# Deeper input and residual buffers, and earlier attention-output loads, in the stage between attention and the experts

A Trainium2 kernel in raw Bass, reviewed for correctness before it was run.

## The reference

~~~python
import numpy as np
import jax
import jax.numpy as jnp
def _softmax(x, axis=-1):
    return jax.nn.softmax(x, axis=axis)
def _gelu(x):
    return jax.nn.gelu(x, approximate=True)
def _silu(x):
    return jax.nn.silu(x)
def _sigmoid(x):
    return jax.nn.sigmoid(x)
def _layernorm(x, axis=-1, eps=1e-05):
    m = jnp.mean(x, axis=axis, keepdims=True)
    v = jnp.var(x, axis=axis, keepdims=True)
    return (x - m) / jnp.sqrt(v + eps)
def _scatter_add(tgt, idx, src, axis=0):
    return tgt.at[idx].add(src)
def _segment_sum(src, seg, n):
    return jax.ops.segment_sum(src, seg, n)
kernel_name = 'mk_cond_seq_d1_seqx_r4_e9ce3f'
def setup_inputs(seed: int=0):
    np.random.seed(seed)
    _w = jnp.asarray
    def _rec_inputs():
        import jax
        import jax.numpy as jnp
        _rk = jax.random.key(seed)
        x = 1.648e-05 + 1 * jax.random.normal(jax.random.fold_in(_rk, 1), (2, 1024, 288), jnp.float32)
        _lenS = 1024 - jax.random.randint(jax.random.fold_in(_rk, 7), (2,), 0, max(1, 1024 // 4) + 1, jnp.int32)
        _lenS2 = 1024 - jax.random.randint(jax.random.fold_in(_rk, 8), (2,), 0, max(1, 1024 // 4) + 1, jnp.int32)
        cond_1152 = 0.00914911 + 1.00357 * jax.random.normal(jax.random.fold_in(_rk, 11), (2, 288), jnp.float32)
        return (x, cond_1152)
    x, cond_1152 = _rec_inputs()
    def _L0_cond_setup():
        import jax, jax.numpy as jnp
        import numpy as np
        NUM_HEADS = 16
        NUM_EXPERTS = 4
        TOP_K = 2
        LN_EPS = 1e-06
        def _ln(h):
            mu = jnp.mean(h, axis=-1, keepdims=True)
            var = jnp.var(h, axis=-1, keepdims=True)
            return (h - mu) * jax.lax.rsqrt(var + LN_EPS)
        def _modulate(h, shift, scale):
            return h * (1.0 + scale[:, None, :]) + shift[:, None, :]
        key = jax.random.key(seed)
        ks = jax.random.split(key, 12)
        B, N, C = (8, 256, 288)
        H = 4 * C
        E = NUM_EXPERTS
        s = 0.02
        return {'x': jax.random.normal(ks[0], (B, N, C), jnp.float32), 'c': jax.random.normal(ks[1], (B, C), jnp.float32), 'w_adaln': jax.random.normal(ks[2], (C, 6 * C), jnp.float32) * s, 'b_adaln': jnp.zeros((6 * C,), jnp.float32), 'w_qkv': jax.random.normal(ks[3], (C, 3 * C), jnp.float32) * s, 'b_qkv': jnp.zeros((3 * C,), jnp.float32), 'w_proj': jax.random.normal(ks[4], (C, C), jnp.float32) * s, 'b_proj': jnp.zeros((C,), jnp.float32), 'w_gate': jax.random.normal(ks[5], (C, E), jnp.float32) * s, 'w1': jax.random.normal(ks[6], (E, C, H), jnp.float32) * s, 'b1': jnp.zeros((E, H), jnp.float32), 'w2': jax.random.normal(ks[7], (E, H, C), jnp.float32) * s, 'b2': jnp.zeros((E, C), jnp.float32)}
    _L0_cond_all = _L0_cond_setup()
    _L0_cond_in = {k: v for k, v in _L0_cond_all.items() if k in ('w_adaln', 'b_adaln', 'w_qkv', 'b_qkv', 'w_proj', 'b_proj', 'w_gate', 'w1', 'b1', 'w2', 'b2')}
    del _L0_cond_all
    return {'x': x, 'cond_1152': cond_1152, 'L0_cond_w_adaln': _L0_cond_in['w_adaln'], 'L0_cond_b_adaln': _L0_cond_in['b_adaln'], 'L0_cond_w_qkv': _L0_cond_in['w_qkv'], 'L0_cond_b_qkv': _L0_cond_in['b_qkv'], 'L0_cond_w_proj': _L0_cond_in['w_proj'], 'L0_cond_b_proj': _L0_cond_in['b_proj'], 'L0_cond_w_gate': _L0_cond_in['w_gate'], 'L0_cond_w1': _L0_cond_in['w1'], 'L0_cond_b1': _L0_cond_in['b1'], 'L0_cond_w2': _L0_cond_in['w2'], 'L0_cond_b2': _L0_cond_in['b2']}
def reference(x, cond_1152, L0_cond_w_adaln, L0_cond_b_adaln, L0_cond_w_qkv, L0_cond_b_qkv, L0_cond_w_proj, L0_cond_b_proj, L0_cond_w_gate, L0_cond_w1, L0_cond_b1, L0_cond_w2, L0_cond_b2):
    import jax
    import jax.numpy as jnp
    def _L0_cond_ref(x, c, w_adaln, b_adaln, w_qkv, b_qkv, w_proj, b_proj, w_gate, w1, b1, w2, b2):
        import jax, jax.numpy as jnp
        import numpy as np
        NUM_HEADS = 16
        NUM_EXPERTS = 4
        TOP_K = 2
        LN_EPS = 1e-06
        def _ln(h):
            mu = jnp.mean(h, axis=-1, keepdims=True)
            var = jnp.var(h, axis=-1, keepdims=True)
            return (h - mu) * jax.lax.rsqrt(var + LN_EPS)
        def _modulate(h, shift, scale):
            return h * (1.0 + scale[:, None, :]) + shift[:, None, :]
        B, N, C = x.shape
        nh = NUM_HEADS
        hd = C // nh
        mod = jax.nn.silu(c) @ w_adaln + b_adaln
        sh_msa, sc_msa, g_msa, sh_mlp, sc_mlp, g_mlp = jnp.split(mod, 6, axis=-1)
        h = _modulate(_ln(x), sh_msa, sc_msa)
        qkv = (h @ w_qkv + b_qkv).reshape(B, N, 3, nh, hd).transpose(2, 0, 3, 1, 4)
        q, k, v = (qkv[0], qkv[1], qkv[2])
        attn = jax.nn.softmax(jnp.einsum('bhqd,bhkd->bhqk', q, k) * hd ** (-0.5), axis=-1)
        o = jnp.einsum('bhqk,bhkd->bhqd', attn, v).transpose(0, 2, 1, 3).reshape(B, N, C)
        o = o @ w_proj + b_proj
        x = x + g_msa[:, None, :] * o
        xn = _modulate(_ln(x), sh_mlp, sc_mlp)
        xf = xn.reshape(-1, C)
        gate_logits = xf @ w_gate
        topk_logits, topk_idx = jax.lax.top_k(gate_logits, TOP_K)
        gates = jax.nn.softmax(topk_logits, axis=-1)
        cw = jnp.sum(jax.nn.one_hot(topk_idx, NUM_EXPERTS, dtype=xf.dtype) * gates[..., None], axis=1)
        hmid = jax.nn.gelu(jnp.einsum('tc,ech->eth', xf, w1) + b1[:, None, :], approximate=True)
        eo = jnp.einsum('eth,ehc->etc', hmid, w2) + b2[:, None, :]
        moe = jnp.einsum('te,etc->tc', cw, eo).reshape(B, N, C)
        return x + g_mlp[:, None, :] * moe
    x = _L0_cond_ref(x, cond_1152, L0_cond_w_adaln, L0_cond_b_adaln, L0_cond_w_qkv, L0_cond_b_qkv, L0_cond_w_proj, L0_cond_b_proj, L0_cond_w_gate, L0_cond_w1, L0_cond_b1, L0_cond_w2, L0_cond_b2)
    return x
_drawn_inputs = setup_inputs
def setup_inputs(seed=0):
    import zlib
    import numpy as np
    out = dict(_drawn_inputs(seed))
    spreads = {'L0_cond_b_adaln': (0.0, 0.428),
     'L0_cond_b_qkv': (0.0, 0.8),
     'L0_cond_b_proj': (0.0, 0.339),
     'L0_cond_b1': (0.0, 0.8),
     'L0_cond_b2': (0.0, 0.525)}
    factors = {'L0_cond_w_qkv': 8.0,
     'L0_cond_w_proj': 5.351,
     'L0_cond_w_gate': 2.874,
     'L0_cond_w1': 2.695}
    for name, (base, spread) in spreads.items():
        noise = np.random.default_rng([zlib.crc32(name.encode()), seed]).standard_normal(out[name].shape)
        drawn = base * np.exp(spread * noise) if base else spread * noise
        out[name] = jnp.asarray(drawn.astype(out[name].dtype))
    for name, factor in factors.items():
        out[name] = (out[name] * factor).astype(out[name].dtype)
    return out
~~~

## The kernel before

This version passed the check below.

Parts that the change does not touch are left out, as marked.

~~~python
from contextlib import ExitStack
import concourse.bass as bass
from concourse import mybir
ALU = mybir.AluOpType
ACT = mybir.ActivationFunctionType
AX = mybir.AxisListType
F32 = mybir.dt.float32
F32R = mybir.dt.float32r
P = 128
B, N, C = 2, 1024, 288
T = B * N
NT = T // P
NH, HD = 16, 18
HP = 32
HA = HD + 1
GH = 4
NG = NH // GH
GG = B * NG
GC = GH * HD
HALF = N // 2
KT = N // P
QT = HALF // P
MOD = 6 * C
NE, H = 4, 1152
HT = H // P
CH = 512
NCH = T // CH
TCH = CH // P
EXPERT_WORDS = (3 + 2) * H + 2 * HT * C
REM = C - 2 * P
LN_EPS = 1e-6
SCALE = HD ** -0.5
SH_MSA, SC_MSA = 0, C
G_MSA, SH_MLP, SC_MLP, G_MLP = 0, C, 2 * C, 3 * C
PRODUCTS = [(0, 0, 0, 0), (0, 1, 0, 1), (0, 2, 0, 2), (0, 0, 1, 0), (0, 1, 1, 1), (1, 0, 0, 0), (1, 1, 0, 1)]
def f32(ap):
    return ap.bitcast(F32)
def split_weights(eng, hi, lo, raw, done):
    n = done[1]
    eng.tensor_copy(hi, raw).then_inc(done[0], 1)
    eng.wait_ge(done[0], n + 1)
    eng.tensor_tensor(lo, raw[:, 0:2], f32(hi[:, 0:2]), ALU.subtract).then_inc(done[0], 1)
    for i, q in enumerate((1, 3)):
        s = slice(q * HP, q * HP + REM)
        eng.wait_ge(done[0], n + 2 + i)
        eng.tensor_tensor(hi[s, 2], raw[s, 2], f32(hi[s, 2]), ALU.subtract).then_inc(done[0], 1)
    eng.wait_ge(done[0], n + 4)
def load_rows(eng, dst, w, sem):
    eng.dma_start(dst[:, 0:2], w[0:2 * P].rearrange("(k p) n -> p k n", p=P)).then_inc(sem, 16)
    for q in range(4):
        eng.dma_start(dst[q * HP:q * HP + REM, 2], w[2 * P:C]).then_inc(sem, 16)
LOADS = 5
def rounds(*stages, extra=None):
    for r in range(NT + max(d for d, _ in stages)):
        for d, stage in stages:
            if 0 <= r - d < NT:
                stage(r - d)
        if extra:
            extra(r)
def build_kernel(nc, x, cond, w_adaln, b_adaln, w_qkv, b_qkv, w_proj, b_proj, w_gate, w1, b1, w2, b2, out):
    outer = ExitStack()
    def sb(stack, name, shape, dt=F32):
        return stack.enter_context(nc.sbuf_tensor(name, shape, dt))
    def pb(stack, name, shape, dt=F32):
        return stack.enter_context(nc.psum_tensor(name, shape, dt))
    def sem(stack, name):
        return stack.enter_context(nc.semaphore(name))
    o_dram = nc.dram_tensor("o_scratch", (B, 2, P, QT, C), F32, kind="Internal").ap()
    xt = x.rearrange("b (t p) c -> p (b t) c", p=P)
    ot = out.rearrange("b (t p) c -> p (b t) c", p=P)
    outer.enter_context(nc.allow_non_contiguous_dma(reason="biases and the condition are laid out by column"))
    with outer:
        stretch = sb(outer, "stretch", [P, max(5 * T, EXPERT_WORDS)], F32R)
        x_hi = stretch[:, 0:3 * T].rearrange("p (k t) -> p k t", k=3)
        x_lo = stretch[:, 3 * T:5 * T].rearrange("p (k t) -> p k t", k=2)
        late = LateWeights(nc, sb, sem, outer, w_proj, b_proj, w_gate, w1, b1, w2, stretch)
        mod_late = sb(outer, "mod_late", [P, B, 4 * C])
        ident = sb(outer, "ident", [P, P])
        half_neg = sb(outer, "half_neg", [P, NT])
        setup_and_attention = ExitStack()
        with setup_and_attention:
            v_aug = sb(setup_and_attention, "v_aug", [P, NT, NH, HA])
            wqk = (sb(setup_and_attention, "wqk_raw", [P, 3, 2, GC]),
                   sb(setup_and_attention, "wqk_hi", [P, 3, 2, GH, HP], F32R),
                   sb(setup_and_attention, "wqk_lo", [P, 2, 2, GH, HP], F32R),
                   sb(setup_and_attention, "bqk", [P, GG, 2]),
                   sem(setup_and_attention, "w_ld"), sem(setup_and_attention, "w_split"),
                   sem(setup_and_attention, "bias_ld"))
            parts = sb(setup_and_attention, "parts", [P, 4, 2, HALF], F32R)
            late.stage_in(parts)
            setup(nc, sb, pb, sem, xt, cond, w_adaln, b_adaln, w_qkv, b_qkv, x_hi, x_lo, mod_late, ident, half_neg, v_aug,
                  wqk)
            attention(nc, sb, pb, sem, w_qkv, x_hi, x_lo, ident, v_aug, wqk, parts, o_dram, late)
        experts(nc, sb, pb, sem, xt, ot, o_dram, b2, mod_late, ident, half_neg, late)
def split_tiles(flat, hi_tiles, lo_tiles, n, at):
    mid, end = at + hi_tiles * n, at + (hi_tiles + lo_tiles) * n
    return (flat[:, at:mid].rearrange("p (k n) -> p k n", k=hi_tiles),
            flat[:, mid:end].rearrange("p (k n) -> p k n", k=lo_tiles))
class LateWeights:
    PIECE = 3 * P
    PIECES = 6
    def __init__(self, nc, sb, sem, outer, w_proj, b_proj, w_gate, w1, b1, w2, stretch):
        self.nc, self.w_proj, self.b_proj, self.w_gate, self.w1, self.b1, self.w2 = \
            nc, w_proj, b_proj, w_gate, w1, b1, w2
        self.wp_hi = sb(outer, "wp_hi", [P, 3, C], F32R)
        self.wp_lo = sb(outer, "wp_lo", [P, 2, C], F32R)
        self.wg_hi = sb(outer, "wg_hi", [P, 3, NE], F32R)
        self.wg_lo = sb(outer, "wg_lo", [P, 2, NE], F32R)
        self.bp_raw = sb(outer, "bp_raw", [2 * HP, C])
        self.bp = sb(outer, "bp", [2 * HP, C], F32R)
        self.ones = sb(outer, "ones", [2 * HP, P], F32R)
        self.b1c = sb(outer, "b1c", [P, NE, HT])
        self.b1_ld = sem(outer, "b1_ld")
        self.bp_zero = sem(outer, "bp_zero")
        self.bp_ld = sem(outer, "bp_ld")
        self.bp_ok = sem(outer, "bp_ok")
        self.wp_ld = sem(outer, "wp_ld")
        self.wg_ld = sem(outer, "wg_ld")
        self.wp_ok = sem(outer, "wp_ok")
# ... lines 120 to 177 left out
    def split_piece(self, pool, e, i):
# ... lines 179 to 186 left out
        pool.wait_ge(self.piece_ld[i % 2], 16 * (loads[2] * e + loads[i // 2]))
        nc.gpsimd.tensor_copy(hi, raw).then_inc(self.piece_hi, 1)
        pool.wait_ge(self.piece_hi, self.PIECES * e + i + 1)
        if i >= 3:
            nc.gpsimd.tensor_tensor(lo, raw, f32(hi), ALU.subtract).then_inc(self.piece_ok, 1)
            return
        steps = 6 * e + 2 * i
        nc.gpsimd.tensor_tensor(lo, raw[:, 0:2], f32(hi[:, 0:2]), ALU.subtract).then_inc(self.piece_step, 1)
        pool.wait_ge(self.piece_step, steps + 1)
        nc.gpsimd.tensor_tensor(hi[HP:2 * HP, 2], raw[HP:2 * HP, 2], f32(hi[HP:2 * HP, 2]), ALU.subtract)\
          .then_inc(self.piece_step, 1)
        pool.wait_ge(self.piece_step, steps + 2)
        nc.gpsimd.tensor_tensor(hi[3 * HP:P, 2], raw[3 * HP:P, 2], f32(hi[3 * HP:P, 2]), ALU.subtract)\
          .then_inc(self.piece_ok, 1)
        pool.wait_ge(self.piece_ok, self.PIECES * e + i + 1)
# ... lines 202 to 223 left out
def setup(nc, sb, pb, sem, xt, cond, w_adaln, b_adaln, w_qkv, b_qkv, x_hi, x_lo, mod_late, ident, half_neg, v_aug,
          wqk):
    ctx = ExitStack()
    KC, KN = 96, 3
    wqk_raw, wqk_hi, wqk_lo, bqk, w_ld, _, bias_ld = wqk
    with ctx:
        mod_early = sb(ctx, "mod_early", [P, B, 2 * C])
        x_in = sb(ctx, "x_in", [P, NT, C])
        cond_t = sb(ctx, "cond_t", [KC, KN, B])
        sig = sb(ctx, "sig", [KC, KN, B])
# ... lines 234 to 239 left out
        wv_lo = sb(ctx, "wv_lo", [P, 2, C], F32R)
        stats = sb(ctx, "stats", [P, NT, 6])
        mv = sb(ctx, "mv", [P, NT, 2])
        veps = sb(ctx, "veps", [P, NT])
        rstd = sb(ctx, "rstd", [P, NT])
# ... lines 245 to 264 left out
        scale_ok = sem(ctx, "scale_ok")
        stat_ok = sem(ctx, "stat_ok")
        mv_ok = sem(ctx, "mv_ok")
        veps_ok = sem(ctx, "veps_ok")
# ... lines 269 to 279 left out
        MOD_BLOCKS = [(b, j) for b in range(B) for j in (1, 0)] + [(b, j) for b in range(B) for j in range(2, 6)]
        EARLY = 2 * C
        block = ctx.enter_context(nc.Block())
        @block.sync
        def _(sp):
            for b in range(B):
                sp.dma_start(cond_t[:, :, b], cond[b].rearrange("(k p) -> p k", p=KC)).then_inc(cond_ld, 16)
            for part, cols in enumerate((slice(0, EARLY), slice(EARLY, MOD))):
# ... lines 288 to 291 left out
                if part == 0:
                    for i in range(0, NT, 4):
                        sp.dma_start(x_in[:, i:i + 4], xt[:, i:i + 4]).then_inc(x_ld[i // 4], 16)
            load_group_weights(sp, w_qkv, wqk_raw, w_ld, 0)
            sp.wait_ge(bias_zero, 2)
            for h in range(GH):
                for a in range(2):
                    for b in range(B):
                        sp.dma_start(bqk[h * HP:h * HP + HD, b * NG:(b + 1) * NG, a],
                                     b_qkv[a * C:(a + 1) * C].rearrange("(g h d) -> h d g", h=GH, d=HD)[h])\
                          .then_inc(bias_ld, 16)
        @block.gpsimd
        def _(pool):
            nc.gpsimd.memset(ident[:], 0.0).then_inc(const_ok, 1)
            nc.gpsimd.memset(half_neg[:], -0.5).then_inc(const_ok, 1)
            pool.wait_ge(const_ok, 2)
            nc.gpsimd.affine_select(out=ident[:], in_=ident[:], compare_op=ALU.not_equal, fill=1.0, base=0,
                                    pattern=[[-1, P]], channel_multiplier=1).then_inc(const_ok, 1)
            pool.wait_ge(wv_ld, 16 * LOADS)
            split_weights(pool, wv_hi[:], wv_lo[:], wv_raw[:], (wv_ok, 0))
            nc.gpsimd.memset(bqk[:, :, 0], 0.0).then_inc(bias_zero, 1)
            nc.gpsimd.memset(bqk[:, :, 1], 1.0).then_inc(bias_zero, 1)
            nc.gpsimd.memset(f32(wqk_hi[:]), 0.0).then_inc(bias_zero, 1)
            nc.gpsimd.memset(f32(wqk_lo[:]), 0.0).then_inc(bias_zero, 1)
            for b in range(B):
                s = slice(b * KT, (b + 1) * KT)
                pool.wait_ge(veps_ok, b + 1)
                nc.gpsimd.tensor_tensor(rstd[:, s], veps[:, s], half_neg[:, s], ALU.pow).then_inc(rstd_ok, 1)
            def add_shift(t):
                pool.wait_ge(xm_ok, t + 1)
                if t >= 4:
                    pool.wait_ge(t_ok, t - 3)
                nc.gpsimd.tensor_tensor(h[:, t % 4, 0:C], xm[:, t % 2], mod_early[:, t // KT, SH_MSA:SH_MSA + C],
                                        ALU.add).then_inc(h_ok, 1)
            rounds((2, add_shift))
            pool.wait_ge(bias_zero, 4)
            split_group_weights(pool, wqk, 0)
        @block.scalar
        def _(act):
# ... lines 331 to 335 left out
            def normalise(t):
                act.wait_ge(shift_ok, 2 * (t // KT) + 2)
                if t >= 2:
                    act.wait_ge(xm_ok, t - 1)
                nc.scalar.activation(xn[:, t % 2], x_in[:, t], ACT.Identity, scale=rstd[:, t:t + 1],
                                     bias=shift[:, t:t + 1]).then_inc(xn_ok, 1)
            def remainder(t):
# ... lines 343 to 345 left out
            def high_part(t):
                act.wait_ge(t_ok, t + 1)
                nc.scalar.copy(x_hi[:, :, t * P:(t + 1) * P], t_ps[t % 3][:]).then_inc(hi_ok, 1)
            rounds((5, high_part), (3, remainder), (0, normalise))
        @block.vector
        def _(dve):
            nc.vector.memset(silu_b[KC:KC + 1, KN - 1], 1.0).then_inc(silu_ok, 1)
            nc.vector.memset(v_aug[:, :, :, HD:HA], 1.0)
            dve.wait_ge(exp_ok, 1)
            nc.vector.tensor_scalar(sig[:], sig[:], 1.0, None, ALU.add).then_inc(silu_step, 1)
            dve.wait_ge(silu_step, 1)
            nc.vector.reciprocal(sig[:], sig[:]).then_inc(silu_step, 1)
# ... lines 358 to 363 left out
            def moments(b):
                for t in range(b * KT, (b + 1) * KT):
                    dve.wait_ge(x_ld[t // 4], 16)
                    nc.vector.bn_stats(stats[:, t], x_in[:, t]).then_inc(stat_ok, 1)
                for t in range(b * KT, (b + 1) * KT):
                    dve.wait_ge(stat_ok, t + 1)
                    nc.vector.bn_aggr(mv[:, t], stats[:, t]).then_inc(mv_ok, 1)
                s = slice(b * KT, (b + 1) * KT)
                dve.wait_ge(mv_ok, (b + 1) * KT)
                nc.vector.tensor_scalar(veps[:, s], mv[:, s, 1], LN_EPS, None, ALU.add).then_inc(veps_ok, 1)
            def shifts(b):
                s = slice(b * KT, (b + 1) * KT)
                dve.wait_ge(rstd_ok, b + 1)
                nc.vector.tensor_tensor(shift[:, s], mv[:, s, 0], rstd[:, s], ALU.mult).then_inc(shift_ok, 1)
                dve.wait_ge(shift_ok, 2 * b + 1)
                nc.vector.tensor_scalar(shift[:, s], shift[:, s], -1.0, None, ALU.mult).then_inc(shift_ok, 1)
            def modulation(i):
                b, j = MOD_BLOCKS[i]
                dve.wait_ge(mod_mm, i + 1)
                dst = mod_early[:, b, j * C:(j + 1) * C] if j < 2 else mod_late[:, b, (j - 2) * C:(j - 1) * C]
                nc.vector.tensor_scalar(dst, mod_ps[i % 3][:, 0:C], 1.0 if j in (1, 4) else 0.0, None, ALU.add)\
                  .then_inc(mod_ok, 1)
            moments(0)
# ... lines 387 to 405 left out
            def values(t):
                dve.wait_ge(v_mm, t + 1)
                nc.vector.tensor_tensor(v_aug[:, t, :, 0:HD], v_ps[t % 2][:, 0:C].rearrange("p (h d) -> p h d", d=HD),
                                        bv[:].rearrange("p (h d) -> p h d", d=HD), ALU.add).then_inc(v_ok, 1)
            def late_modulation(r):
                if 2 * B + r < len(MOD_BLOCKS):
                    modulation(2 * B + r)
            rounds((8, values), (6, low_parts), (1, scale), extra=late_modulation)
        @block.tensor
        def _(pe):
# ... lines 416 to 446 left out
            def late_modulation(r):
                if 2 * B + r < len(MOD_BLOCKS):
                    modulation(2 * B + r)
            rounds((7, values), (4, transposes), extra=late_modulation)
STEPS = 2 * KT
MAXIMA = GH * QT
LATE = 4
WIDE = 3
AHEAD = 24
# ... lines 456 to 477 left out
def attention(nc, sb, pb, sem, w_qkv, x_hi, x_lo, ident, v_aug, wqk, parts, o_dram, late):
    ctx = ExitStack()
    with ctx:
        wqk_raw, wqk_hi, wqk_lo, bqk, w_ld, w_split, bias_ld = wqk
        proj_f = sb(ctx, "proj_f", [P, 2, HALF])
        Q_LO, Q_HI, K_HI, K_LO = range(4)
        rows_dram = nc.dram_tensor("rows_scratch", (GG, 2, 2, GH * QT, P), F32, kind="Internal").ap()
# ... lines 485 to 529 left out
        def _(sp):
# ... lines 531 to 545 left out
            def load_rows_of_max(g, half):
# ... lines 547 to 551 left out
                for part, q in enumerate((0, 2)):
                    sp.dma_start(f32(stack[s][q * HP + HD:q * HP + HA, :, 0, half]),
                                 rows_dram[g, half, part].rearrange("(a h t) n -> a h (t n)", a=1, h=GH))\
                      .then_inc(rows_ld[half], 16)
            def store(g, half):
                n = 2 * g + half
                sp.wait_ge(out_ok, n + 1)
# ... lines 559 to 565 left out
            for g in range(GG):
# ... lines 567 to 570 left out
                else:
                    load_rows_of_max(g, 1)
                    store(g - 1, 1)
                if g == 2:
                    late.load_biases(sp)
# ... lines 576 to 584 left out
                if g + 1 < GG:
                    load_rows_of_max(g + 1, 0)
                store(g, 0)
                if g == GG - 2:
                    for i in (2, 3):
                        late.load_piece(sp, 0, i)
                load_w(g + 3)
            store(GG - 1, 1)
            for half in range(2):
                sp.wait_ge(out_st[half], 16 * GG)
        @block.gpsimd
        def _(pool):
            def split_w(g):
# ... lines 598 to 600 left out
            split_w(1)
            late.clear_bias_rows(nc.gpsimd)
            for u in range(4):
                low_part(pool, 1, u)
# ... lines 605 to 611 left out
            pool.wait_ge(proj_mm, 4 * GG)
            late.split_projections(nc.gpsimd)
            for i in range(late.PIECES):
                late.split_piece(pool, 0, i)
# ... lines 616 to 663 left out
        def _(dve):
            nc.vector.memset(o_ps[:], 0.0).then_inc(zero_ok, 1)
            dve.sem_inc(max_free, 2)
            def maximum(g, m):
# ... lines 668 to 670 left out
                nc.vector.tensor_reduce(negmax[:, half, g % 2, m % 16:m % 16 + 1],
                                        m_ps[m % 2][:], AX.X, ALU.max, negate=True).then_inc(max_free, 1)
            def rows(g, half):
                n = 2 * g + half
# ... lines 675 to 770 left out
                    if isinstance(n, int) and n == 0:
                        pe.wait_ge(zero_ok, 1)
                    else:
                        pe.wait_ge(o_evac, n)
                tile = (g // NG) * KT + kt
                for h in range(GH):
                    mm = nc.tensor.matmul(o_ps[h * HP:h * HP + HA], v_aug[:, tile, (g % NG) * GH + h],
                                          probs[:, st % 2, h], start=(kt == 0), stop=(kt == KT - 1))
                mm.then_inc(pv_free, 1)
            for u in range(4):
                project(0, u)
            for m in range(MAXIMA):
                maximum(0, m)
                if m % 4 == 3:
                    project(1, m // 4)
            rows(0, 0)
            for m in range(MAXIMA, AHEAD):
                maximum(0, m)
            for g in range(GG):
                for st, (tiles, units, row_turns, out_turns) in enumerate(zip(*plan(g))):
                    if four_banks(g, st):
                        scores(g, st, range(GH))
                        values(g, st - 1)
                        for turn in out_turns:
                            outputs(*turn)
                        continue
                    scores(g, st, (0,))
                    for tile in tiles[:1]:
                        maximum(*tile)
                    scores(g, st, (1,))
                    if st >= 1:
                        values(g, st - 1)
                    elif g >= 1:
                        values(g - 1, STEPS - 1)
                    scores(g, st, (2,))
                    for tile in tiles[1:2]:
                        maximum(*tile)
                    scores(g, st, (3,))
                    for tile in tiles[2:]:
                        maximum(*tile)
                    for turn in row_turns:
                        rows(*turn)
                    for turn in out_turns:
                        outputs(*turn)
                    for unit in units:
                        project(*unit)
            values(GG - 1, STEPS - 1)
            outputs(GG - 1, 1)
def experts(nc, sb, pb, sem, xt, ot, o_dram, b2, mod_late, ident, half_neg, late):
    ctx = ExitStack()
    x1_dram = nc.dram_tensor("x1_scratch", (P, NT, C), F32, kind="Internal").ap()
    with ctx:
        late.w_raw = sb(ctx, "w_raw", [P, 2, 3, late.PIECE])
        x_hi = sb(ctx, "x2_hi", [P, 3, T], F32R)
        x_lo = sb(ctx, "x2_lo", [P, 2, T], F32R)
        b2b = sb(ctx, "b2b", [P, NE, C])
        gate_ps = pb(ctx, "gate_ps", [P, NT, NE])
        b2_ld = sem(ctx, "b2_ld")
        between(nc, sb, pb, sem, xt, o_dram, b2, x_hi, x_lo, mod_late, ident, half_neg, x1_dram, b2b,
                b2_ld, gate_ps, late)
        late.add_place(sb(ctx, "place1", [P, EXPERT_WORDS], F32R))
        mixture(nc, sb, pb, sem, ot, x_hi, x_lo, mod_late, x1_dram, b2b, b2_ld, gate_ps, late)
def between(nc, sb, pb, sem, xt, o_dram, b2, x_hi, x_lo, mod_late, ident, half_neg, x1_dram, b2b,
            b2_ld, gate_ps, late):
    ctx = ExitStack()
    with ctx:
        o_in = sb(ctx, "o_in", [P, 4, 3 * P])
        x_in = sb(ctx, "xr", [P, 4, C])
        ot_hi = sb(ctx, "ot_hi", [P, 3, 3, P], F32R)
        ot_lo = sb(ctx, "ot_lo", [P, 3, 2, P], F32R)
        gy = sb(ctx, "gy", [P, 2, C])
        x1 = sb(ctx, "x1", [P, 4, C])
        stats = sb(ctx, "stats2", [P, 2, 6])
        mv = sb(ctx, "mv2", [P, 4, 2])
        veps = sb(ctx, "veps2", [P, NT])
        rstd = sb(ctx, "rstd2", [P, NT])
        xc = sb(ctx, "xc", [P, 3, C])
        xs = sb(ctx, "xs", [P, 3, C])
        h = sb(ctx, "h2", [P, 4, 3 * P])
        to_ps = [pb(ctx, f"to_ps{i}", [P, 3, P]) for i in range(3)]
        y_ps = [pb(ctx, f"y_ps{i}", [P, 512]) for i in range(2)]
        tx_ps = [pb(ctx, f"tx_ps{i}", [P, 3, P]) for i in range(2)]
        o_ld = [sem(ctx, f"o_ld{i}") for i in range(4)]
        xr_ld = [sem(ctx, f"xr_ld{i}") for i in range(4)]
        x1_st = [sem(ctx, f"x1_st{i}") for i in range(4)]
        orem_ok = sem(ctx, "orem_ok")
        to_mm = sem(ctx, "to_mm")
        ohi_ok = sem(ctx, "ohi_ok")
        olo_ok = sem(ctx, "olo_ok")
        y_mm = sem(ctx, "y_mm")
        gy_ok = sem(ctx, "gy_ok")
        x1_ok = sem(ctx, "x1_ok")
        stat_ok = sem(ctx, "stat_ok2")
        mv_ok = sem(ctx, "mv_ok2")
        veps_ok = sem(ctx, "veps_ok2")
        rstd_ok = sem(ctx, "rstd_ok2")
        xc_ok = sem(ctx, "xc_ok")
        xs_ok = sem(ctx, "xs_ok")
        h_ok = sem(ctx, "h_ok2")
        rem_ok = sem(ctx, "rem_ok2")
        tx_mm = sem(ctx, "tx_mm")
        hi_ok = sem(ctx, "hi_ok2")
        lo_ok = sem(ctx, "lo_ok2")
        gate_mm = sem(ctx, "gate_mm")
        block = ctx.enter_context(nc.Block())
        @block.sync
        def _(sp):
            def load(t):
                b, half, qt = t // KT, (t % KT) // QT, t % QT
                if t >= 4:
                    sp.wait_ge(to_mm, t - 3)
                sp.dma_start(o_in[:, t % 4, 0:C], o_dram[b, half, :, qt]).then_inc(o_ld[t % 4], 16)
            def load_x(t):
                if t >= 4:
                    sp.wait_ge(x1_ok, t - 3)
                sp.dma_start(x_in[:, t % 4], xt[:, t]).then_inc(xr_ld[t % 4], 16)
            def store(t):
                sp.wait_ge(x1_ok, t + 1)
                sp.dma_start(x1_dram[:, t], x1[:, t % 4]).then_inc(x1_st[t % 4], 16)
            rounds((7, store), (2, load_x), (0, load))
            sp.dma_start(b2b[:], b2.rearrange("(a e) n -> a e n", a=1).broadcast_to([P, NE, C])).then_inc(b2_ld, 16)
            for i in range(4):
                sp.wait_ge(x1_st[i], 16 * (NT // 4))
        @block.gpsimd
        def _(pool):
            def add_x(t):
                pool.wait_ge(gy_ok, t + 1)
                pool.wait_ge(xr_ld[t % 4], 16 * (t // 4 + 1))
                if t >= 4:
                    pool.wait_ge(x1_st[t % 4], 16 * (t // 4))
                    pool.wait_ge(xc_ok, t - 3)
                nc.gpsimd.tensor_tensor(x1[:, t % 4], x_in[:, t % 4], gy[:, t % 2], ALU.add).then_inc(x1_ok, 1)
            def root(t):
                pool.wait_ge(veps_ok, t + 1)
                nc.gpsimd.tensor_tensor(rstd[:, t:t + 1], veps[:, t:t + 1], half_neg[:, t:t + 1], ALU.pow)\
                  .then_inc(rstd_ok, 1)
            def add_shift(t):
                pool.wait_ge(xs_ok, t + 1)
                if t >= 4:
                    pool.wait_ge(tx_mm, t - 3)
                nc.gpsimd.tensor_tensor(h[:, t % 4, 0:C], xs[:, t % 3], mod_late[:, t // KT, SH_MLP:SH_MLP + C],
                                        ALU.add).then_inc(h_ok, 1)
            rounds((12, add_shift), (10, root), (6, add_x))
        @block.scalar
        def _(act):
            def remainder(src, buf):
                rem = src[:, buf, 2 * P:C].unsqueeze(1).broadcast_to([P, 3, REM])
                return nc.scalar.copy(src[:, buf, C:3 * P].rearrange("p (q c) -> p q c", q=3), rem)
            def attn_remainder(t):
                act.wait_ge(o_ld[t % 4], 16 * (t // 4 + 1))
                remainder(o_in, t % 4).then_inc(orem_ok, 1)
            def attn_high(t):
                act.wait_ge(to_mm, t + 1)
                if t >= 3:
                    act.wait_ge(y_mm, t - 2)
                nc.scalar.copy(ot_hi[:, t % 3], to_ps[t % 3][:]).then_inc(ohi_ok, 1)
            def scale(t):
                act.wait_ge(xc_ok, t + 1)
                act.wait_ge(rstd_ok, t + 1)
                if t >= 3:
                    act.wait_ge(h_ok, t - 2)
                nc.scalar.activation(xs[:, t % 3], xc[:, t % 3], ACT.Copy, scale=rstd[:, t:t + 1]).then_inc(xs_ok, 1)
            def x_remainder(t):
                act.wait_ge(h_ok, t + 1)
                remainder(h, t % 4).then_inc(rem_ok, 1)
            def x_high(t):
                act.wait_ge(tx_mm, t + 1)
                nc.scalar.copy(x_hi[:, :, t * P:(t + 1) * P], tx_ps[t % 2][:]).then_inc(hi_ok, 1)
            rounds((15, x_high), (13, x_remainder), (11, scale), (2, attn_high), (0, attn_remainder))
        @block.vector
        def _(dve):
            def attn_low(t):
                dve.wait_ge(ohi_ok, t + 1)
                nc.vector.tensor_tensor(ot_lo[:, t % 3], to_ps[t % 3][:, 0:2], f32(ot_hi[:, t % 3, 0:2]), ALU.subtract)
                nc.vector.tensor_tensor(ot_hi[2 * HP:P, t % 3, 2], to_ps[t % 3][2 * HP:P, 2],
                                        f32(ot_hi[2 * HP:P, t % 3, 2]), ALU.subtract).then_inc(olo_ok, 1)
            def gate(t):
                dve.wait_ge(y_mm, t + 1)
                if t >= 2:
                    dve.wait_ge(x1_ok, t - 1)
                nc.vector.tensor_tensor(gy[:, t % 2], y_ps[t % 2][:, 0:C], mod_late[:, t // KT, G_MSA:G_MSA + C],
                                        ALU.mult).then_inc(gy_ok, 1)
            def moments(t):
                dve.wait_ge(x1_ok, t + 1)
                nc.vector.bn_stats(stats[:, t % 2], x1[:, t % 4]).then_inc(stat_ok, 1)
            def mean_and_variance(t):
                dve.wait_ge(stat_ok, t + 1)
                nc.vector.bn_aggr(mv[:, t % 4], stats[:, t % 2]).then_inc(mv_ok, 1)
            def variance_and_centre(t):
                dve.wait_ge(mv_ok, t + 1)
                if t >= 3:
                    dve.wait_ge(xs_ok, t - 2)
                nc.vector.tensor_scalar(veps[:, t:t + 1], mv[:, t % 4, 1:2], LN_EPS, None, ALU.add)\
                  .then_inc(veps_ok, 1)
                nc.vector.scalar_tensor_tensor(out=xc[:, t % 3], in0=x1[:, t % 4], scalar=mv[:, t % 4, 0:1],
                                               in1=mod_late[:, t // KT, SC_MLP:SC_MLP + C],
                                               op0=ALU.subtract, op1=ALU.mult).then_inc(xc_ok, 1)
            def x_low(t):
                s = slice(t * P, (t + 1) * P)
                dve.wait_ge(hi_ok, t + 1)
                nc.vector.tensor_tensor(x_lo[:, :, s], tx_ps[t % 2][:, 0:2], f32(x_hi[:, 0:2, s]), ALU.subtract)
                nc.vector.tensor_tensor(x_hi[2 * HP:P, 2, s], tx_ps[t % 2][2 * HP:P, 2], f32(x_hi[2 * HP:P, 2, s]),
                                        ALU.subtract).then_inc(lo_ok, 1)
            rounds((16, x_low), (9, variance_and_centre), (8, mean_and_variance), (7, moments),
                   (5, gate), (3, attn_low))
        @block.tensor
        def _(pe):
            def attn_transposes(t):
                pe.wait_ge(orem_ok, t + 1)
                if t >= 3:
                    pe.wait_ge(olo_ok, t - 2)
                for k in range(3):
                    mm = nc.tensor.transpose(to_ps[t % 3][:, k], o_in[:, t % 4, k * P:(k + 1) * P], ident[:])
                mm.then_inc(to_mm, 1)
            def project(t):
                pe.wait_ge(olo_ok, t + 1)
                if t == 0:
                    pe.wait_ge(late.wp_ok, 4)
                    pe.wait_ge(late.bp_ok, 4)
                if t >= 2:
                    pe.wait_ge(gy_ok, t - 1)
                nc.tensor.matmul(y_ps[t % 2][:, 0:C], late.ones[:], late.bp[:], start=True, stop=False)
                for i, (xs, xk, ws, wk) in enumerate(PRODUCTS):
                    mm = nc.tensor.matmul(y_ps[t % 2][:, 0:C], (ot_hi, ot_lo)[xs][:, t % 3, xk],
                                          (late.wp_hi, late.wp_lo)[ws][:, wk],
                                          start=False, stop=(i == 6))
                mm.then_inc(y_mm, 1)
            def x_transposes(t):
                pe.wait_ge(rem_ok, t + 1)
                if t >= 2:
                    pe.wait_ge(lo_ok, t - 1)
                for k in range(3):
                    mm = nc.tensor.transpose(tx_ps[t % 2][:, k], h[:, t % 4, k * P:(k + 1) * P], ident[:])
                mm.then_inc(tx_mm, 1)
            def gate(t):
                pe.wait_ge(lo_ok, t + 1)
                if t == 0:
                    pe.wait_ge(late.wg_ok, 4)
                for i, (xs, xk, ws, wk) in enumerate(PRODUCTS):
                    mm = nc.tensor.matmul(gate_ps[:, t], (x_hi, x_lo)[xs][:, xk, t * P:(t + 1) * P],
                                          (late.wg_hi, late.wg_lo)[ws][:, wk], start=(i == 0), stop=(i == 6))
                mm.then_inc(gate_mm, 1)
            rounds((17, gate), (14, x_transposes), (4, project), (1, attn_transposes))
def mixture(nc, sb, pb, sem, ot, x_hi, x_lo, mod_late, x1_dram, b2b, b2_ld, gate_ps, late):
    ctx = ExitStack()
    RING = 3
    LAG = 2
    assert HT % RING == 0
    with ctx:
        hid = sb(ctx, "hid", [P, RING, CH])
        hid_hi = sb(ctx, "hid_hi", [P, RING, CH], F32R)
        hid_lo = sb(ctx, "hid_lo", [P, RING, CH], F32R)
        acc = sb(ctx, "acc", [P, NT, C])
        part = sb(ctx, "part", [P, TCH, C])
        x1 = sb(ctx, "x1_in", [P, 2, C])
        gated = sb(ctx, "gated", [P, 2, C])
        res = sb(ctx, "res", [P, 2, C])
        logits = sb(ctx, "logits", [P, NT, NE])
        beats = sb(ctx, "beats", [P, NT, NE, NE])
        rank = sb(ctx, "rank", [P, NT, NE])
# ... lines 1031 to 1070 left out
        def _(sp):
# ... lines 1072 to 1074 left out
            for t in range(NT):
                if t >= 2:
                    sp.wait_ge(res_ok, t - 1)
                sp.dma_start(x1[:, t % 2], x1_dram[:, t]).then_inc(x1_ld[t % 2], 16)
                if t >= 1:
                    sp.wait_ge(res_ok, t)
# ... lines 1081 to 1083 left out
            for i in range(2):
                sp.wait_ge(out_st[i], 16 * NT // 2)
        @block.gpsimd
        def _(pool):
            pool.sem_inc(add_ok, TCH)
            for e in range(NE):
                for c in range(NCH):
# ... lines 1091 to 1095 left out
                    for t in range(TCH):
# ... lines 1097 to 1099 left out
                        pool.wait_ge(part_ok, TCH + n + 1)
                        nc.gpsimd.tensor_tensor(acc[:, tile], acc[:, tile], part[:, t], ALU.add).then_inc(add_ok, 1)
        @block.scalar
        def _(act):
# ... lines 1104 to 1124 left out
        def _(dve):
# ... lines 1126 to 1129 left out
            dve.wait_ge(logits_ok, 1)
            nc.vector.tensor_reduce(top[:], logits[:], AX.X, ALU.max).then_inc(top_ok, 1)
            compared = 0
            for i in range(NE):
# ... lines 1134 to 1142 left out
            dve.wait_ge(beats_ok, compared)
            nc.vector.tensor_reduce(rank[:], beats[:], AX.X, ALU.add).then_inc(rank_ok, 1)
            dve.wait_ge(rank_ok, 1)
            dve.wait_ge(gexp_ok, 1)
            nc.vector.scalar_tensor_tensor(out=kept[:], in0=rank[:], scalar=2.0, in1=weight[:], op0=ALU.is_lt,
                                           op1=ALU.mult).then_inc(kept_ok, 1)
            dve.wait_ge(kept_ok, 1)
            nc.vector.tensor_reduce(wsum[:], kept[:], AX.X, ALU.add).then_inc(wsum_ok, 1)
            dve.wait_ge(wsum_ok, 1)
            nc.vector.reciprocal(winv[:], wsum[:]).then_inc(winv_ok, 1)
# ... lines 1153 to 1157 left out
            def finish(tile):
# ... lines 1159 to 1164 left out
                if tile >= 2:
                    dve.wait_ge(out_st[tile % 2], 16 * (tile // 2))
                nc.vector.tensor_tensor(res[:, tile % 2], gated[:, tile % 2], x1[:, tile % 2], ALU.add)\
                  .then_inc(res_ok, 1)
            for e in range(NE):
                def chunk(c, n, e=e):
                    for ht in range(HT):
# ... lines 1172 to 1178 left out
                        if 3 <= ht < 3 + TCH:
# ... lines 1180 to 1183 left out
                            else:
                                dve.wait_ge(add_ok, TCH + n * TCH + t + 1 - NT)
                                nc.vector.scalar_tensor_tensor(out=acc_t, in0=b2b[:, e], scalar=cw_t, in1=acc_t,
                                                               op0=ALU.mult, op1=ALU.add).then_inc(bias_ok, 1)
                        if e == NE - 1 and c >= 1 and ht in (2, 4, 6, 8):
                            finish(TCH * (c - 1) + ht // 2 - 1)
# ... lines 1190 to 1225 left out
_INS = ["x", "cond_1152", "L0_cond_w_adaln", "L0_cond_b_adaln", "L0_cond_w_qkv", "L0_cond_b_qkv", "L0_cond_w_proj",
        "L0_cond_b_proj", "L0_cond_w_gate", "L0_cond_w1", "L0_cond_b1", "L0_cond_w2", "L0_cond_b2"]
def kernel(**inputs):
# ... lines 1229 to 1233 left out
    for name in _INS:
        a = np.ascontiguousarray(inputs[name])
        arrays[f"in_{name}"] = a
        args.append(nc.dram_tensor(f"in_{name}", a.shape, mybir.dt.from_np(a.dtype), kind="ExternalInput").ap())
    out = nc.dram_tensor("out", (B, N, C), F32, kind="ExternalOutput").ap()
# ... lines 1239 to 1242 left out
~~~

## The change

The stage that projects the attention output, adds the residual and normalises for the experts gets six slots instead of four for the residual input `xr` and for the sum `x1`, with one load and one store semaphore per slot. The loads of the attention output move two rounds ahead, which `rounds` now allows by starting at the smallest stage offset when that is negative. The stores of `x1` move two rounds later, so that the sync queue waits less on sums that are not ready. The arithmetic is unchanged.

~~~diff
--- before.py
+++ after.py
@@ -50,9 +50,9 @@
     for q in range(4):
         eng.dma_start(dst[q * HP:q * HP + REM, 2], w[2 * P:C]).then_inc(sem, 16)
 LOADS = 5
 def rounds(*stages, extra=None):
-    for r in range(NT + max(d for d, _ in stages)):
+    for r in range(min(0, *(d for d, _ in stages)), NT + max(d for d, _ in stages)):
         for d, stage in stages:
             if 0 <= r - d < NT:
                 stage(r - d)
         if extra:
@@ -832,15 +832,16 @@
         mixture(nc, sb, pb, sem, ot, x_hi, x_lo, mod_late, x1_dram, b2b, b2_ld, gate_ps, late)
 def between(nc, sb, pb, sem, xt, o_dram, b2, x_hi, x_lo, mod_late, ident, half_neg, x1_dram, b2b,
             b2_ld, gate_ps, late):
     ctx = ExitStack()
+    DEEP = 6
     with ctx:
         o_in = sb(ctx, "o_in", [P, 4, 3 * P])
-        x_in = sb(ctx, "xr", [P, 4, C])
+        x_in = sb(ctx, "xr", [P, DEEP, C])
         ot_hi = sb(ctx, "ot_hi", [P, 3, 3, P], F32R)
         ot_lo = sb(ctx, "ot_lo", [P, 3, 2, P], F32R)
         gy = sb(ctx, "gy", [P, 2, C])
-        x1 = sb(ctx, "x1", [P, 4, C])
+        x1 = sb(ctx, "x1", [P, DEEP, C])
         stats = sb(ctx, "stats2", [P, 2, 6])
         mv = sb(ctx, "mv2", [P, 4, 2])
         veps = sb(ctx, "veps2", [P, NT])
         rstd = sb(ctx, "rstd2", [P, NT])
@@ -850,10 +851,10 @@
         to_ps = [pb(ctx, f"to_ps{i}", [P, 3, P]) for i in range(3)]
         y_ps = [pb(ctx, f"y_ps{i}", [P, 512]) for i in range(2)]
         tx_ps = [pb(ctx, f"tx_ps{i}", [P, 3, P]) for i in range(2)]
         o_ld = [sem(ctx, f"o_ld{i}") for i in range(4)]
-        xr_ld = [sem(ctx, f"xr_ld{i}") for i in range(4)]
-        x1_st = [sem(ctx, f"x1_st{i}") for i in range(4)]
+        xr_ld = [sem(ctx, f"xr_ld{i}") for i in range(DEEP)]
+        x1_st = [sem(ctx, f"x1_st{i}") for i in range(DEEP)]
         orem_ok = sem(ctx, "orem_ok")
         to_mm = sem(ctx, "to_mm")
         ohi_ok = sem(ctx, "ohi_ok")
         olo_ok = sem(ctx, "olo_ok")
@@ -880,27 +881,27 @@
                 if t >= 4:
                     sp.wait_ge(to_mm, t - 3)
                 sp.dma_start(o_in[:, t % 4, 0:C], o_dram[b, half, :, qt]).then_inc(o_ld[t % 4], 16)
             def load_x(t):
-                if t >= 4:
-                    sp.wait_ge(x1_ok, t - 3)
-                sp.dma_start(x_in[:, t % 4], xt[:, t]).then_inc(xr_ld[t % 4], 16)
+                if t >= DEEP:
+                    sp.wait_ge(x1_ok, t - DEEP + 1)
+                sp.dma_start(x_in[:, t % DEEP], xt[:, t]).then_inc(xr_ld[t % DEEP], 16)
             def store(t):
                 sp.wait_ge(x1_ok, t + 1)
-                sp.dma_start(x1_dram[:, t], x1[:, t % 4]).then_inc(x1_st[t % 4], 16)
-            rounds((7, store), (2, load_x), (0, load))
+                sp.dma_start(x1_dram[:, t], x1[:, t % DEEP]).then_inc(x1_st[t % DEEP], 16)
+            rounds((9, store), (2, load_x), (-2, load))
             sp.dma_start(b2b[:], b2.rearrange("(a e) n -> a e n", a=1).broadcast_to([P, NE, C])).then_inc(b2_ld, 16)
-            for i in range(4):
-                sp.wait_ge(x1_st[i], 16 * (NT // 4))
+            for i in range(DEEP):
+                sp.wait_ge(x1_st[i], 16 * len(range(i, NT, DEEP)))
         @block.gpsimd
         def _(pool):
             def add_x(t):
                 pool.wait_ge(gy_ok, t + 1)
-                pool.wait_ge(xr_ld[t % 4], 16 * (t // 4 + 1))
-                if t >= 4:
-                    pool.wait_ge(x1_st[t % 4], 16 * (t // 4))
-                    pool.wait_ge(xc_ok, t - 3)
-                nc.gpsimd.tensor_tensor(x1[:, t % 4], x_in[:, t % 4], gy[:, t % 2], ALU.add).then_inc(x1_ok, 1)
+                pool.wait_ge(xr_ld[t % DEEP], 16 * (t // DEEP + 1))
+                if t >= DEEP:
+                    pool.wait_ge(x1_st[t % DEEP], 16 * (t // DEEP))
+                    pool.wait_ge(xc_ok, t - DEEP + 1)
+                nc.gpsimd.tensor_tensor(x1[:, t % DEEP], x_in[:, t % DEEP], gy[:, t % 2], ALU.add).then_inc(x1_ok, 1)
             def root(t):
                 pool.wait_ge(veps_ok, t + 1)
                 nc.gpsimd.tensor_tensor(rstd[:, t:t + 1], veps[:, t:t + 1], half_neg[:, t:t + 1], ALU.pow)\
                   .then_inc(rstd_ok, 1)
@@ -951,9 +952,9 @@
                 nc.vector.tensor_tensor(gy[:, t % 2], y_ps[t % 2][:, 0:C], mod_late[:, t // KT, G_MSA:G_MSA + C],
                                         ALU.mult).then_inc(gy_ok, 1)
             def moments(t):
                 dve.wait_ge(x1_ok, t + 1)
-                nc.vector.bn_stats(stats[:, t % 2], x1[:, t % 4]).then_inc(stat_ok, 1)
+                nc.vector.bn_stats(stats[:, t % 2], x1[:, t % DEEP]).then_inc(stat_ok, 1)
             def mean_and_variance(t):
                 dve.wait_ge(stat_ok, t + 1)
                 nc.vector.bn_aggr(mv[:, t % 4], stats[:, t % 2]).then_inc(mv_ok, 1)
             def variance_and_centre(t):
@@ -961,9 +962,9 @@
                 if t >= 3:
                     dve.wait_ge(xs_ok, t - 2)
                 nc.vector.tensor_scalar(veps[:, t:t + 1], mv[:, t % 4, 1:2], LN_EPS, None, ALU.add)\
                   .then_inc(veps_ok, 1)
-                nc.vector.scalar_tensor_tensor(out=xc[:, t % 3], in0=x1[:, t % 4], scalar=mv[:, t % 4, 0:1],
+                nc.vector.scalar_tensor_tensor(out=xc[:, t % 3], in0=x1[:, t % DEEP], scalar=mv[:, t % 4, 0:1],
                                                in1=mod_late[:, t // KT, SC_MLP:SC_MLP + C],
                                                op0=ALU.subtract, op1=ALU.mult).then_inc(xc_ok, 1)
             def x_low(t):
                 s = slice(t * P, (t + 1) * P)
~~~

## The check

The check is the build for the chip, then a run in the instruction-level simulator with its race detector on. The run must end, and the outputs must be finite and agree with the reference within bounds. The ways it can end:

A. it passes
B. a data race: two accesses to the same memory (SBUF, PSUM or DRAM) that nothing orders, a PSUM bank conflict among them
C. a semaphore race: a wait that different increments can meet, or an increment or clear that is not ordered with a wait and can change what the wait sees
D. deadlock or hang: instructions wait on each other for ever, whether the build finds the cycle, the simulator stops, or the run times out
E. NaN or inf turns up in an output or on the way
F. wrong values: finite, but they differ from the reference by more than the check allows
G. a read of memory that was never written or still holds another tile's data, or an access out of bounds
H. the build refuses the kernel: no space, an operand or instruction that the hardware rules do not allow, or a check of the builder such as low-precision accumulation
I. the chip stops the program with an error

## The review, before the run

`rounds`: the start is `min(0, *(d for d, _ in stages))`. Every other caller has offsets of 0 or more, so its range and its `extra` calls are unchanged. With `(9, store), (2, load_x), (-2, load)` the range is -2 to 24. `load` runs tiles 0–15 in rounds -2 to 13, `load_x` in 2 to 17, and `store` in 9 to 24. No tile is skipped.

`xr` slots: `load_x(t)` rewrites the slot of tile t-6 after `sp.wait_ge(x1_ok, t - DEEP + 1)`. That value means `add_x(t-6)` has finished, and it is the slot's only reader. `add_x` waits for `16 * (t // DEEP + 1)` on the slot's own semaphore. No second load on that semaphore can be in flight, because the next one waits for this `add_x`.

`x1` slots: the readers of tile t-6 are its store, `moments` and `variance_and_centre`. `add_x(t)` waits for `x1_st[t % DEEP]` at `16 * (t // DEEP)`, which covers the store. It also waits for `xc_ok` at t-5, which covers both DVE readers, since `stat_ok` and `mv_ok` chain `moments` before the centring. All five accesses of `x1` and `x_in` were changed to `% DEEP`.

Final store waits: `16 * len(range(i, NT, DEEP))` gives 48 for slots 0–3 and 32 for slots 4 and 5. That is 16 stores, so `x1_dram` is complete before the mixture reads it.

`o_in` keeps four slots. `load(t)` still waits for `to_mm` at t-3, meaning the transposes of t-4 are done, and those follow ACT's remainder copy. Issuing it earlier does not weaken this order.

Orders that the old, tighter wait might have given for free: `mv` still has four slots. `bn_aggr(t)` follows `variance_and_centre(t-1)` on DVE, which waits for `xs_ok` at t-3. So `scale(t-4)` is done, and therefore the centring of t-4 that read the slot. For `stats`, the wait on `mv_ok` at t-1 inside `variance_and_centre(t-2)` precedes `moments(t)`. `gy`, `xc`, `xs` and `h` have their own unchanged waits.

Deadlock is the least trusted place, because SP is one in-order queue. `add_x(t)` needs `store(t-6)`, in SP round t+3. Before that store stand `load_x(t)`, needing `x1_ok` t-5, and `load(t+4)`, needing `to_mm` t+1.

The transposes of tile t are in PE round t+1, behind `project(t-3)`. That needs `gy` of t-5, whose gate waits for `x1_ok` t-6. They also need `attn_low(t-3)`, which stands behind `moments(t-7)` on DVE. All of these use sums earlier than t.

Pool also puts `add_shift(t-6)` and `root(t-4)` before `add_x(t)`. `add_shift(t-6)` needs `scale(t-6)` in ACT round t+5, behind `attn_remainder(t+4)` and `attn_high(t+2)`. These need `load(t+4)`, already placed in SP round t+2, and the transposes of t+2. Those transposes stand behind `project(t-1)`, which needs `gy` of t-3. `root(t-4)` needs DVE round t+5, behind `attn_low(t+1)` and `gate(t-1)`, the latter needing the sum of t-3. Again there is no dependence on the sum of t, so no cycle.

At the start, loads 0–3 need no wait. `load(4)` waits only for the first transposes, which do not need `xr`.

Space: the two buffers add 4 × 288 words, or 4,608 bytes per partition. Counting the declared tensors of the outer, expert and between scopes gives about 160 KB per partition, below the roughly 208 KiB that the Trainium skill's page "SBUF — State Buffer" calls usable. PSUM tensors are untouched. Four more semaphores bring this scope to 35.

Numerics, dtypes and operand shapes are unchanged.

Chances: A 95, B 1, C 1, D 1, E 0, F 0.5, G 0.5, H 1, I 0.

Forecast: A

## The result

The version passed the check.

## An earlier try

An earlier version of this change deadlocked:

~~~text
DeadlockException: Deadlock detected!
simulate(): machine quiescent with 48 timeline(s) still parked — deadlock:
  core 0 I-113: parked on SemWait { wait: SyncWait { sync_type: semaphore, id: 140, ant_name: Some("xm_ok"), wait_mode: sem_ge_imm, wait_value: Some(2), wait_reg: None }, receive_overhead_ns: 35 }
  core 0 I-115: parked on DeviceAcquire { device: Engine { engine: Pool, component: WAIT_STAGE }, role: OTHER, parts: DeviceParts { mask: 65535, mode: 0 } }
  core 0 I-117: parked on DeviceAcquire { device: Engine { engine: Pool, component: WAIT_STAGE }, role: OTHER, parts: DeviceParts { mask: 65535, mode: 0 } }
  core 0 I-119: parked on DeviceAcquire { device: Engine { engine: Pool, component: WAIT_STAGE }, role: OTHER, parts: DeviceParts { mask: 65535, mode: 0 } }
  core 0 I-185: parked on SemWait { wait: SyncWait { sync_type: semaphore, id: 140, ant_name: Some("xm_ok"), wait_mode: sem_ge_imm, wait_value: Some(2), wait_reg: None }, receive_overhead_ns: 8 }
  core 0 I-187: parked on DeviceAcquire { device: Engine { engine: Activation, component: WAIT_STAGE }, role: OTHER, parts: DeviceParts { mask: 65535, mode: 0 } }
[cut]
~~~

From that version to this one:

~~~diff
--- before.py
+++ after.py
@@ -45,19 +45,19 @@
         eng.wait_ge(done[0], n + 2 + i)
         eng.tensor_tensor(hi[s, 2], raw[s, 2], f32(hi[s, 2]), ALU.subtract).then_inc(done[0], 1)
     eng.wait_ge(done[0], n + 4)
 def load_rows(eng, dst, w, sem):
     eng.dma_start(dst[:, 0:2], w[0:2 * P].rearrange("(k p) n -> p k n", p=P)).then_inc(sem, 16)
     for q in range(4):
         eng.dma_start(dst[q * HP:q * HP + REM, 2], w[2 * P:C]).then_inc(sem, 16)
 LOADS = 5
 def rounds(*stages, extra=None):
-    for r in range(min(d for d, _ in stages), NT + max(d for d, _ in stages)):
+    for r in range(min(0, *(d for d, _ in stages)), NT + max(d for d, _ in stages)):
         for d, stage in stages:
             if 0 <= r - d < NT:
                 stage(r - d)
         if extra:
             extra(r)
 def build_kernel(nc, x, cond, w_adaln, b_adaln, w_qkv, b_qkv, w_proj, b_proj, w_gate, w1, b1, w2, b2, out):
     outer = ExitStack()
     def sb(stack, name, shape, dt=F32):
         return stack.enter_context(nc.sbuf_tensor(name, shape, dt))
~~~

## Which parts matter

Each of these was run through the same check:

- the change without its part at lines 842 to 855 (from `x1 = sb(ctx, "x1", [P, 4, C])`) of the kernel before: was refused by the build ("IndexError: list index out of range /   line 877, in between: @block.sync /   line 891, in _: rounds((9, store), (2, load_x), (-2, load))")
- the change without its part at lines 884 to 893 (from `if t >= 4:`) of the kernel before: deadlocked ("DeadlockException: Deadlock detected! / simulate(): machine quiescent with 9 timeline(s) still parked — deadlock: /   core 0 I-6388: parked on SemWait { wait: SyncWait { sync_type: semaphore, id: 196, ant_name: Some("x1_ok"), wait_mode: sem_ge_imm, wait_value: Some(5), wait_reg: None }, receive_overhead_ns: 0 }")
- the change without its part at lines 898 to 902 (from `pool.wait_ge(xr_ld[t % 4], 16 * (t // 4 + 1))`) of the kernel before: read memory that it had not written, or went out of bounds ("RuntimeError: Attempt to read data for sbuf tensor x1 (id: 62) accessed memory that's potentially conflicting with /   - wa (line 63, ")

## Why

The version passed, so the places below held. The earlier try and two of the three runs with a part left out show where it could have broken. The third was refused at build.

**Where `rounds` starts.** The new start is `min(0, *(d for d, _ in stages))`. In the new SP call the smallest offset is -2, so `load(0)` runs in round -2. The guard `0 <= r - d < NT` keeps every stage to tiles 0–15. Callers with no negative offset still start at round 0.

The earlier try used `min(d for d, _ in stages)`, which also raised the start where all offsets are positive. In `setup`, DVE's call `rounds((8, values), (6, low_parts), (1, scale), extra=late_modulation)` then starts at round 1. PE's `rounds((7, values), (4, transposes), extra=late_modulation)` starts at round 4. The `extra` call depends on `r` itself: `modulation(2 * B + r)`. DVE therefore drops block 4, and PE drops blocks 4 to 7.

In code order, DVE in round 1 runs `scale(0)` and then `modulation(5)`, which waits for `mod_mm` at 6. `scale(1)` comes only in round 2. PE in round 4 runs `transposes(0)` and then its first late block. In round 5 it runs `transposes(1)` before the next block.

By that count `mod_mm` is at 4 when PE comes to its first late block. This assumes one increment of `mod_mm` per block and that `scale` raises `xm_ok`; the lines for both are left out. `transposes(1)` needs Pool's `add_shift(1)`, which waits for `xm_ok` at 2, and that comes from `scale(1)`. On that reading DVE waits for PE, and PE waits for DVE: its first late block, `modulation(8)`, waits for `mod_ok` at 6, which DVE has raised only to 4. The tool text shows a wait for `xm_ok` at 2 beside parked Pool entries and another beside Activation entries. These fit `add_shift(1)` and `normalise(3)`. The DVE and PE entries are not in the printed text.

Starting the range at plain 0 would drop `load(0)` and `load(1)`. ACT would then wait on `o_ld[0]`, whose first increment would come from `load(4)`. That load waits for `to_mm` at 1, and so for the tile-0 work behind ACT's wait (not run).

**Six slots, the same on every engine.** With the SP part left out, SP signals `xr_ld[t % 4]`, while Pool waits for `xr_ld[t % DEEP]`. SP's `load_x(4)` signals `xr_ld[0]`, and nothing ever signals `xr_ld[4]`. Pool's `add_x(4)` waits for it for ever, so `x1_ok` stays at 4. The printed wait for `x1_ok` at 5 fits SP's `load_x(8)` or DVE's `moments(4)`; the line does not say which.

With Pool's part left out, `add_x(4)` writes `x1[:, 0]`, while DVE and SP read slot 4 for that tile. The simulator refused a read of `x1` over bytes linked to `wa`. Which reader it was is not shown.

Without the larger `x1` and the longer semaphore lists (`xr` kept its six slots in that run), indexing a list of semaphores fails in the SP call, so the build stops.

**Reuse.** `load_x(t)` waits for `x1_ok` at `t - DEEP + 1`, which means `add_x(t-6)` is done reading. `add_x(t)` waits for the slot's store, `16 * (t // DEEP)`, and for `xc_ok` at `t - DEEP + 1`. That covers the last DVE reader. No printed run loosens these waits alone.

**The final wait.** `16 * len(range(i, NT, DEEP))` gives 48 for slots 0–3 and 32 for slots 4 and 5. Using `NT // DEEP` would give 32 everywhere and leave the last stores of slots 0–3 unawaited. The old 64 could never be reached (neither was run).

**Not settled.** No run says whether six slots are the fewest that work with stores at offset 9, or whether the change is faster.

## On a chip

No run on a chip is shown, so timing and any gain in speed stay open. The page "DMA: Bandwidth & Descriptors" of the Trainium skill warns that two DMAs in flight on one semaphore can satisfy a wait early. The code avoids this for `xr_ld` and `x1_st` with one semaphore per slot and waits that keep the next load or store on it from starting before the previous one has landed.

## The review in hindsight

The review forecast a pass, and that is what happened. One deciding step was its first: "Every other caller has offsets of 0 or more, so its range and its `extra` calls are unchanged." That is exactly where the earlier try deadlocked, because `extra` takes the raw round number and the callers with smallest offsets 1 and 4 lost rounds in which `extra` had work.

The check that "All five accesses of `x1` and `x_in` were changed to `% DEEP`" was the other deciding one; the five instructions hold six such accesses, and all six were changed. The runs with the SP part and with the Pool part left out both fail when one engine keeps four slots. The review also worked through SP's in-order queue with tile offsets instead of trusting the deeper buffers.

It gave `rounds` only a short paragraph and named SP's queue as the least trusted place. The earlier try shows that the shared helper deserved at least as much suspicion. That is a matter of ranking: its reading of the line was correct.

## What to carry to other kernels

When a helper that drives loops on several engines changes its range, recompute the first and last round for every caller, and look for callbacks that use the raw round number. A start raised by one caller's offsets can drop work that another engine waits for. When a buffer gains slots, change the slot index, the semaphore index and the trip count together on every engine that writes, reads, loads or stores it. In the runs here, leaving one engine at the old depth gave a hang in one case and a read of bytes not written for that tensor in the other.
